# A change to a kernel

A Trainium2 kernel in raw Bass for eight cores. Each change is traced through the code before it is run; then its result is given, and at the end why.

## The inputs

From the reference program:

~~~python
kernel_name = 'mk_conv_preact_d2_conv_nchw1024_ae31a1'
~~~

The reference program's inputs, by name, type and shape, before any split over the cores:

~~~text
x: float32 [128, 1024, 14, 14]
L1_conv_w1: float32 [256, 1024, 1, 1]
L1_conv_w2: float32 [256, 256, 3, 3]
L1_conv_w3: float32 [1024, 256, 1, 1]
L1_conv_g1: float32 [256]
L1_conv_b1: float32 [256]
L1_conv_m1: float32 [256]
L1_conv_v1: float32 [256]
L1_conv_g2: float32 [256]
L1_conv_b2: float32 [256]
L1_conv_m2: float32 [256]
L1_conv_v2: float32 [256]
L1_conv_g3: float32 [1024]
L1_conv_b3: float32 [1024]
L1_conv_m3: float32 [1024]
L1_conv_v3: float32 [1024]
~~~

## The kernel

This version passes the check below. Parts that the changes do not touch are left out, as marked.

~~~python
from contextlib import ExitStack
import concourse.bass as bass
from concourse import mybir
F32 = mybir.dt.float32
F32R = mybir.dt.float32r
ALU = mybir.AluOpType
ACT = mybir.ActivationFunctionType
CORES = 8
P = 128
SIDE = 14
S = SIDE * SIDE
C = 1024
CJ = C // P
MID = 256
MC = MID // P
S1 = S - P
TAPS = 9
POINTS = 4
TILES = SIDE // 2
HALF = TILES * 2 * SIDE
SLOTS = 5
ZB = 4
BANKS = 4
ROW = 2 * SIDE
WARM_UPS = 12, 10
GROUP_PARTS = 4
GN_EPS = 1e-5
BN_EPS = 1e-5
W1, W2, W3 = CJ * MID, MC * TAPS * MID, MC * C
BN_COLS = MC + MC + CJ
BN_LAST = 2 * MC
STAT_PIECES = 4
TO_POINTS = 1, 2, 0, 3
OF_POINTS = 0, 2, 3, 1
CONSTS = S + S1 + P
def build(nc, x, weights, bn, identity, consts, out):
# ... lines 37 to 40 left out
    with ExitStack() as ctx:
        def sb(name, shape, dt=F32):
            return ctx.enter_context(nc.sbuf_tensor(name, shape, dt))
        def sem(name):
            return ctx.enter_context(nc.semaphore(name))
# ... lines 46 to 93 left out
        conv_ps = [ctx.enter_context(nc.psum_tensor(f"conv_ps{b}", [P, 512], F32)) for b in range(BANKS)]
        gram_ps = [ctx.enter_context(nc.psum_tensor(f"gram_ps{s}", [P, 512], F32)) for s in range(2)]
        corner_ps = ctx.enter_context(nc.psum_tensor("corner_ps", [P, 512], F32))
        stat_ps = ctx.enter_context(nc.psum_tensor("stat_ps", [P, 512], F32))
# ... lines 98 to 117 left out
        def fa_of(n):
            return fa_second if n == 1 else fa
        def f_signals(norm, n, half=1):
            if n >= 2:
                return n + 3
            return 2 * n + half + 1 if norm == 0 else n + 2 * half + 1
        def f_js(n, half):
            return slice(half * CJ // 2, (half + 1) * CJ // 2) if n < 2 else slice(0, CJ)
        def centered_ready(norm, n):
            by_scalar, by_vector = centered[norm], centered_by_vector[norm]
            if norm == 0:
                return (by_vector, n) if 1 <= n <= 2 else (by_scalar, 1 if n == 0 else n - 1)
            return (by_vector, n) if n else (by_scalar, 1)
        def corner_of(n):
            return conv_ps[BANKS - 1] if n == 1 else corner_ps
        PRODUCTS = ((0, 0), (0, 1), (1, 0))
        x_loaded = [[sem(f"x_loaded{i}{s}") for s in range(2)] for i in range(SLOTS)]
# ... lines 135 to 194 left out
        def valid(j):
            return 0 <= j < pairs
        def after(eng, s, value):
            if value > 0:
                eng.wait_ge(s, value)
        def bank_of(stage, m):
            return (0, 2, 3, 1)[m % BANKS] if stage == 3 else m
        def uses_of(t, stage, m):
            if stage == 1:
                return 3 * t
            return 3 * t + 1 + m // BANKS if m % BANKS in (0, 3) else 2 * t + m // BANKS
        def points_at(m, point):
            bank = conv_ps[(2 if m == 0 else 0) + (point in (0, 3))]
            half = HALF * (point in (2, 3))
            return bank[:, half:half + HALF]
        block = ctx.enter_context(nc.Block())
        @block.sync
        def _(sp):
            def load(n):
                slot, s = n // 2 % SLOTS, n % 2
                sp.dma_start(x_ring[:, slot, s].rearrange("p j n -> p (j n)"), x_rows[n]
                             ).then_inc(x_loaded[slot][s], 16)
# ... lines 217 to 239 left out
            def store(t, half, parts=2, part=None):
                part = half if part is None else part
                js = slice(part * CJ // parts, (part + 1) * CJ // parts)
                sp.wait_ge(added, CJ * t + js.stop)
                sp.dma_start(out_pairs[t][:, :, js.start * S:js.stop * S],
                             x_ring[:, t % SLOTS, :, js].rearrange("p s j n -> p s (j n)")
                             ).then_inc(stored[half][t % SLOTS], 16)
# ... lines 247 to 263 left out
        def _(pool):
            nc.gpsimd.memset(ones[:, :], 1.0).then_inc(ones_done, 1)
            def u_terms_of(t):
                pool.wait_ge(scale_done[1], t + 1)
                pool.wait_ge(neg_mean_done[1], t + 1)
                after(pool, u_done, 2 * t)
                slot = t % SLOTS
                nc.gpsimd.tensor_tensor(u_scale[:, :], scale[1][:, slot], ones[:, 0:1].to_broadcast([P, 2]), ALU.add)
                nc.gpsimd.tensor_tensor(u_mean[:, :], neg_mean[0][:, slot], neg_mean[1][:, slot], ALU.add
                                        ).then_inc(u_terms, 1)
                pool.wait_ge(u_terms, 2 * t + 1)
                nc.gpsimd.tensor_tensor(u_shift[:, :, :], bn_shift[:, BN_LAST:].unsqueeze(1).to_broadcast([P, 2, CJ]),
                                        u_mean[:, :].unsqueeze(2).to_broadcast([P, 2, CJ]), ALU.subtract
                                        ).then_inc(u_terms, 1)
            def u_of(n):
                pool.wait_ge(u_terms, 2 * (n // 2) + 2)
                pool.wait_ge(f_lo[1], f_signals(1, n))
                at = x_ring[:, n // 2 % SLOTS, n % 2]
                for j in range(CJ):
                    last = nc.gpsimd.tensor_scalar(at[:, j], at[:, j], u_scale[:, n % 2:n % 2 + 1],
                                                   u_shift[:, n % 2, j:j + 1], ALU.mult, ALU.add)
                last.then_inc(u_done, 1)
            def w2_points_of(k):
                if k == 0:
                    pool.wait_ge(w2_loaded, 16)
                else:
                    pool.wait_ge(w2_points, 3)
                for dx in range(3):
# ... lines 292 to 300 left out
            def w2_lo_of():
                k = 1
                pool.wait_ge(w2_hi, k + 1)
                for lo, raw, hi in ((w2_parts[1][:, k, 0:3], w2_raw[:, k], w2_parts[0][:, k, 0:3]),
                                    (w2_parts[1][:, k, 3:4], all_rows[:, k:k + 1], w2_parts[0][:, k, 3:4])):
                    last = nc.gpsimd.tensor_tensor(lo.rearrange("p i d o -> p (i d o)"), raw.rearrange("p i n -> p (i n)"),
                                                   hi.rearrange("p i d o -> p (i d o)").bitcast(F32), ALU.subtract)
                last.then_inc(w2_lo[1], 1)
# ... lines 309 to 350 left out
        def _(act):
            def root_var(n, j):
                act.wait_ge(var_done[n], j + 1)
                nc.scalar.activation(std[n][:, :], var[n][:, :], ACT.Sqrt).then_inc(std_done[n], 1)
            def center(norm, n):
                act.wait_ge(neg_mean_done[norm], n // 2 + 1)
                at = x_ring[:, n // 2 % SLOTS, n % 2]
                nc.scalar.activation(at, at, ACT.Identity, bias=neg_mean[norm][:, n // 2 % SLOTS, n % 2:n % 2 + 1]
                                     ).then_inc(centered[norm], 1)
            def f1_hi_of(n, half=1):
                act.wait_ge(*centered_ready(0, n))
                act.wait_ge(scale_done[0], n // 2 + 1)
                after(act, gram_done, n if n >= 3 else n - 1)
                js = f_js(n, half)
                nc.scalar.activation(fa_of(n)[:, js, 0], x_ring[:, n // 2 % SLOTS, n % 2, js], ACT.Identity,
                                     scale=scale[0][:, n // 2 % SLOTS, n % 2:n % 2 + 1]).then_inc(f_hi[0], 1)
            def f2_hi_of(n, half=1):
                act.wait_ge(*centered_ready(1, n))
                act.wait_ge(scale_done[1], n // 2 + 1)
                if n >= 2:
                    act.wait_ge(filled[bank_of(1, 1)], uses_of(n // 2 - 1, 1, 1) + 1)
                js = f_js(n, half)
                nc.scalar.activation(fb_hi[:, n % 2, js], x_ring[:, n // 2 % SLOTS, n % 2, js], ACT.Identity,
                                     scale=scale[1][:, n // 2 % SLOTS, n % 2:n % 2 + 1]).then_inc(f_hi[1], 1)
            def copy_hl(n):
                act.wait_ge(diag_done, n + 1)
                after(act, clamped, n - 1)
                nc.scalar.activation(hl0[:, n % 2], gram_ps[n % 2][:, S:2 * S], ACT.Copy)
                nc.scalar.activation(hl1[:, n % 2], corner_of(n)[0:S1, S1:S1 + S], ACT.Copy).then_inc(hl_copied, 1)
            def root_d(n):
                s = n % 2
                act.wait_ge(clamped, n + 1)
                nc.scalar.activation(d0[:, s], d0[:, s], ACT.Sqrt, bias=sq0[:, s:s + 1], scale=-1.0)
                nc.scalar.activation(d1[:, s], d1[:, s], ACT.Sqrt, bias=sq1[:, s:s + 1], scale=-1.0
                                     ).then_inc(rooted, 1)
            def square_of_x1(n):
                s = n % 2
                act.wait_ge(x1_done, n + 1)
                after(act, group_summed[1], n // 2)
                after(act, moments_done[1], n)
                nc.scalar.activation(square_dump[:, :, :], x_ring[:, n // 2 % SLOTS, s], ACT.Square,
                                     scale=(CJ * S) ** -0.5, accum_out=moments[1][:, s, 1:2]
                                     ).then_inc(moments_done[1], 1)
            def gain_of(n):
                s = n % 2
                act.wait_ge(m_spread, n + 1)
                after(act, x1_done, n - 1)
                nc.scalar.activation(gain[:, s], gram_ps[s][:, 0:S], ACT.Identity, bias=1.0,
                                     scale=scale[0][:, n // 2 % SLOTS, s:s + 1]).then_inc(gain_done, 1)
            def square1(t, m):
                bank, uses = bank_of(1, m), uses_of(t, 1, m)
                act.wait_ge(filled[bank], uses + 1)
                if t == 0 and m == 0:
                    act.wait_ge(bn_chain, 9)
                    act.wait_ge(h1_edges, 1)
                after(act, v_made, 2 * (t - 1) + m + 1)
                rows = h1[:, m, 1:SIDE + 1].rearrange("p y c -> p (y c)")
                nc.scalar.activation(rows.rearrange("p (n s) -> p s n", s=2),
                                     conv_ps[bank][:, 0:2 * S].rearrange("p (s n) -> p s n", s=2),
                                     ACT.Square, bias=1.0).then_inc(squared[bank], 1)
                act.wait_ge(squared[bank], uses + 1)
                nc.scalar.activation(rows, rows, ACT.Identity, bias=bn_shift[:, m:m + 1],
                                     scale=bn_scale[:, m:m + 1]).then_inc(affine[0], 1)
            def v_hi_of(t, k):
                act.wait_ge(v_made, 2 * t + k + 1)
                after(act, points_03, 2 * t)
                nc.scalar.activation(v_parts[:, k, 0], v_raw[:, k], ACT.Copy).then_inc(v_hi, 1)
            def copy_point_2(t, m):
                act.wait_ge(points_12, 2 * t + m + 1)
                after(act, sums_12, 2 * t + m)
                nc.scalar.activation(point_2[:, :], points_at(m, 2), ACT.Copy).then_inc(point_2_copied, 1)
            def square2(t, m):
                act.wait_ge(rows_done, 2 * t + m + 1)
                nc.scalar.activation(z[:, m], z[:, m], ACT.Square, bias=1.0).then_inc(squared_2, 1)
                act.wait_ge(squared_2, 2 * t + m + 1)
                nc.scalar.activation(z[:, m], z[:, m], ACT.Identity, bias=bn_shift[:, MC + m:MC + m + 1],
                                     scale=bn_scale[:, MC + m:MC + m + 1]).then_inc(affine[1], 1)
            def h_hi_of(t, m):
                act.wait_ge(affine[1], 2 * t + m + 1)
                after(act, filled[bank_of(3, CJ - 1)], uses_of(t - 1, 3, CJ - 1) + 1 if t else 0)
                nc.scalar.activation(h_parts[:, 0, m], z[:, m], ACT.Copy).then_inc(h_hi, 1)
            def square3(t, j):
                bank, uses = bank_of(3, j), uses_of(t, 3, j)
                act.wait_ge(filled[bank], uses + 1)
                if 2 <= j < 4:
                    act.wait_ge(h_lo, 2 * t + j - 1)
                else:
                    after(act, added, CJ * t + j - 3)
                nc.scalar.activation(z[:, (j + 2) % ZB].rearrange("p (s n) -> p s n", s=2),
                                     conv_ps[bank][:, 0:2 * S].rearrange("p (n s) -> p s n", s=2),
                                     ACT.Square, bias=1.0).then_inc(squared[bank], 1)
            def w3_hi_of():
                act.wait_ge(w3_loaded, 16)
                act.wait_ge(gram_done, 2)
                nc.scalar.activation(w3_parts[0].rearrange("p k j o -> p (k j o)"), w3_raw, ACT.Copy
                                     ).then_inc(w3_hi, 1)
            def step(t):
                b, e = valid(t + 1), valid(t + 2)
                n, n_next = 2 * t + 2, 2 * t + 4
                if b:
                    copy_hl(n)
                    f1_hi_of(n + 1)
                square1(t, 0)
                v_hi_of(t, 0)
                square1(t, 1)
                if b:
                    root_d(n)
                v_hi_of(t, 1)
                if b:
                    copy_hl(n + 1)
                if t == 0:
                    w3_hi_of()
                if e:
                    root_var(0, t + 2)
                    center(0, n_next)
                if b:
                    gain_of(n)
                    root_d(n + 1)
                if e:
                    f1_hi_of(n_next)
                if b:
                    square_of_x1(n)
                copy_point_2(t, 0)
                square2(t, 0)
                h_hi_of(t, 0)
                if b:
                    gain_of(n + 1)
                if e:
                    center(0, n_next + 1)
                if b:
                    square_of_x1(n + 1)
                copy_point_2(t, 1)
                square2(t, 1)
                h_hi_of(t, 1)
                if b:
                    root_var(1, t + 1)
                    f2_hi_of(n)
                if not e:
                    square3(t, 0)
                if b:
                    f2_hi_of(n + 1)
                for j in range(0 if e else 1, CJ):
                    square3(t, j)
            def w2_hi_of(k):
                act.wait_ge(w2_points, 3 * k + 3)
                nc.scalar.activation(w2_parts[0][:, k, 0:3].rearrange("p i d o -> p (i d o)"),
                                     w2_raw[:, k].rearrange("p i n -> p (i n)"), ACT.Copy)
                nc.scalar.activation(w2_parts[0][:, k, 3].rearrange("p d o -> p (d o)"), all_rows[:, k], ACT.Copy
                                     ).then_inc(w2_hi, 1)
            act.wait_ge(bn_chain, 1)
            nc.scalar.activation(bn_std[:, :], bn_in[:, 3, :], ACT.Sqrt).then_inc(bn_std_done, 1)
            root_var(0, 0)
            center(0, 0)
            for n in range(2):
                for half in range(2):
                    f1_hi_of(n, half)
            act.wait_ge(w1_loaded, 16)
            nc.scalar.activation(w1_parts[0][:, :, :], w1_raw.rearrange("p (j o) -> p j o", j=CJ), ACT.Copy
                                 ).then_inc(w1_hi, 1)
            copy_hl(0)
            copy_hl(1)
            root_d(0)
            root_d(1)
            gain_of(0)
            gain_of(1)
            w2_hi_of(0)
            square_of_x1(0)
            square_of_x1(1)
            root_var(0, 1)
            root_var(1, 0)
            center(1, 0)
            for half in range(2):
                f2_hi_of(0, half)
                f2_hi_of(1, half)
            f1_hi_of(2)
            w2_hi_of(1)
            center(0, 3)
            for t in range(pairs):
                step(t)
        @block.vector
        def _(dve):
            def batchnorm():
                dve.wait_ge(bn_std_done, 1)
                nc.vector.reciprocal(bn_std[:, :], bn_std[:, :]).then_inc(bn_chain, 1)
                dve.wait_ge(bn_chain, 2)
                nc.vector.tensor_tensor(bn_scale[:, :], bn_in[:, 3, :], bn_std[:, :], ALU.mult).then_inc(bn_chain, 1)
                dve.wait_ge(bn_chain, 3)
                nc.vector.tensor_tensor(bn_scale[:, :], bn_scale[:, :], bn_std[:, :], ALU.mult).then_inc(bn_chain, 1)
                dve.wait_ge(bn_chain, 4)
                nc.vector.tensor_scalar(bn_scale[:, :], bn_scale[:, :], -0.5, 1.5, ALU.mult, ALU.add
                                        ).then_inc(bn_chain, 1)
                dve.wait_ge(bn_chain, 5)
                nc.vector.tensor_tensor(bn_std[:, :], bn_scale[:, :], bn_std[:, :], ALU.mult).then_inc(bn_chain, 1)
                dve.wait_ge(bn_chain, 6)
                nc.vector.tensor_tensor(bn_scale[:, :], bn_in[:, 0, :], bn_std[:, :], ALU.mult).then_inc(bn_chain, 1)
                dve.wait_ge(bn_chain, 7)
                nc.vector.tensor_tensor(bn_shift[:, :], bn_in[:, 2, :], bn_scale[:, :], ALU.mult).then_inc(bn_chain, 1)
                dve.wait_ge(bn_chain, 8)
                nc.vector.tensor_tensor(bn_shift[:, :], bn_in[:, 1, :], bn_shift[:, :], ALU.subtract).then_inc(bn_chain, 1)
            def stat_pieces(n, which=range(STAT_PIECES)):
                slot, s = n // 2 % SLOTS, n % 2
                row = x_ring[:, slot, s].rearrange("p (a j) n -> p a (j n)", a=STAT_PIECES)
                for a in which:
                    if n < 2 and a == 0:
                        dve.wait_ge(x_half_loaded[s], 16)
                    elif a == 0 or n < 2 and a == STAT_PIECES // 2:
                        dve.wait_ge(x_loaded[slot][s], 16 * (n // 2 // SLOTS) + 16)
                    last = nc.vector.bn_stats(pieces[:, s, a, :], row[:, a])
                if which[-1] == STAT_PIECES - 1:
                    last.then_inc(pieces_done, 1)
            def moments_of(j):
                dve.wait_ge(pieces_done, 2 * j + 2)
                for s in range(2):
                    last = nc.vector.bn_aggr(moments[0][:, s, :], pieces[:, s].rearrange("p a e -> p (a e)"))
                last.then_inc(moments_chain, 1)
                dve.wait_ge(moments_chain, 2 * j + 1)
                nc.vector.tensor_tensor(mean_sq[0][:, :], moments[0][:, :, 0], moments[0][:, :, 0], ALU.mult
                                        ).then_inc(moments_chain, 1)
                dve.wait_ge(moments_chain, 2 * j + 2)
                nc.vector.tensor_tensor(moments[0][:, :, 1], moments[0][:, :, 1], mean_sq[0][:, :], ALU.add
                                        ).then_inc(moments_done[0], 1)
            def x1_of(n):
                s = n % 2
                dve.wait_ge(gain_done, n + 1)
                after(dve, group_summed[1], n // 2)
                at = x_ring[:, n // 2 % SLOTS, s]
                nc.vector.tensor_tensor_reduce(out=at, in0=at, in1=gain[:, s].unsqueeze(1).to_broadcast([P, CJ, S]),
                                               scale=1.0, scalar=0.0, op0=ALU.mult, op1=ALU.add,
                                               accum_out=moments[1][:, s, 0:1]).then_inc(x1_done, 1)
            def group_var(n, j):
                dve.wait_ge(group_summed[n], j + 1)
                nc.vector.tensor_copy(group[n][:, :, :].rearrange("p s e -> p (s e)"), stat_ps[:, 4 * n:4 * n + 4]
                                      ).then_inc(var_chain[n], 1)
                dve.wait_ge(var_chain[n], 3 * j + 1)
                share = 1.0 if n == 0 else 1.0 / (CJ * S)
                nc.vector.tensor_scalar(neg_mean[n][:, j % SLOTS], group[n][:, :, 0], -share, None, ALU.mult
                                        ).then_inc(neg_mean_done[n], 1)
                nc.vector.scalar_tensor_tensor(mean_sq[n][:, :], group[n][:, :, 0], share * share, group[n][:, :, 0],
                                               ALU.mult, ALU.mult).then_inc(var_chain[n], 1)
                dve.wait_ge(var_chain[n], 3 * j + 2)
                nc.vector.tensor_tensor(var[n][:, :], group[n][:, :, 1], mean_sq[n][:, :], ALU.subtract
                                        ).then_inc(var_chain[n], 1)
                dve.wait_ge(var_chain[n], 3 * j + 3)
                nc.vector.tensor_scalar(var[n][:, :], var[n][:, :], 0.0, GN_EPS, ALU.max, ALU.add
                                        ).then_inc(var_done[n], 1)
            def scale_of(n, j):
                dve.wait_ge(std_done[n], j + 1)
                nc.vector.reciprocal(rec[n][:, :], std[n][:, :]).then_inc(scale_chain[n], 1)
                dve.wait_ge(scale_chain[n], 4 * j + 1)
                nc.vector.tensor_tensor(mean_sq[n][:, :], var[n][:, :], rec[n][:, :], ALU.mult
                                        ).then_inc(scale_chain[n], 1)
                dve.wait_ge(scale_chain[n], 4 * j + 2)
                nc.vector.tensor_tensor(mean_sq[n][:, :], mean_sq[n][:, :], rec[n][:, :], ALU.mult
                                        ).then_inc(scale_chain[n], 1)
                dve.wait_ge(scale_chain[n], 4 * j + 3)
                nc.vector.tensor_scalar(mean_sq[n][:, :], mean_sq[n][:, :], -0.5, 1.5, ALU.mult, ALU.add
                                        ).then_inc(scale_chain[n], 1)
                dve.wait_ge(scale_chain[n], 4 * j + 4)
                nc.vector.tensor_tensor(scale[n][:, j % SLOTS], mean_sq[n][:, :], rec[n][:, :], ALU.mult
                                        ).then_inc(scale_done[n], 1)
            def f_lo_of(norm, n, half=1):
                slot, s = n // 2 % SLOTS, n % 2
                js = f_js(n, half)
                if norm == 0:
                    hi, lo = fa_of(n)[:, js, 0], fa_of(n)[:, js, 1]
                else:
                    hi, lo = fb_hi[:, s, js], fb_lo[:, s, js]
                dve.wait_ge(f_hi[norm], f_signals(norm, n, half))
                nc.vector.scalar_tensor_tensor(lo, x_ring[:, slot, s, js], scale[norm][:, slot, s:s + 1], hi.bitcast(F32),
                                               ALU.mult, ALU.subtract).then_inc(f_lo[norm], 1)
            def diag_of(n):
                s = n % 2
                dve.wait_ge(gram_done, n + 1)
                after(dve, diag_done, n)
                nc.vector.tensor_tensor_reduce(
                    out=dump0[:, :, :], in0=gram_ps[s][:, 0:2 * S].rearrange("p (a n) -> p a n", a=2)[:, :, 0:P],
                    in1=eye_once_twice[:, :, :].bitcast(F32),
                    scale=1.0, scalar=0.0, op0=ALU.mult, op1=ALU.add, accum_out=sq0[:, s:s + 1])
                nc.vector.tensor_tensor_reduce(
                    out=dump1[:, :, :], in0=corner_of(n)[0:S1, 0:2 * S].rearrange("p (a n) -> p a n", a=2)[:, :, 0:S1],
                    in1=eye_once_twice[0:S1, :, 0:S1].bitcast(F32),
                    scale=1.0, scalar=0.0, op0=ALU.mult, op1=ALU.add, accum_out=sq1[:, s:s + 1]
                    ).then_inc(diag_done, 1)
            def clamp(n):
                s = n % 2
                dve.wait_ge(hl_copied, n + 1)
                dve.wait_ge(rows_added, n + 1)
                nc.vector.tensor_tensor(d0[:, s], gram_ps[s][:, 0:S], hl0[:, s].bitcast(F32), ALU.add)
                nc.vector.tensor_tensor(d1[:, s], corner_of(n)[0:S1, 0:S1], hl1[:, s, P:S].bitcast(F32), ALU.add
                                        ).then_inc(clamp_chain, 1)
                dve.wait_ge(clamp_chain, n + 1)
                nc.vector.tensor_scalar(d0[:, s], d0[:, s], 2.0, sq0[:, s:s + 1], ALU.mult, ALU.min)
                nc.vector.tensor_scalar(d1[:, s], d1[:, s], 2.0, sq1[:, s:s + 1], ALU.mult, ALU.min
                                        ).then_inc(clamped, 1)
            def damp(n):
                s = n % 2
                dve.wait_ge(rooted, n + 1)
                nc.vector.tensor_tensor_reduce(out=d0[:, s], in0=d0[:, s], in1=dist0, scale=1.0, scalar=0.0,
                                               op0=ALU.mult, op1=ALU.add, accum_out=sum0[:, s:s + 1])
                nc.vector.tensor_tensor(d1[:, s], d1[:, s], dist1, ALU.mult).then_inc(damped, 1)
            def new_m(n):
                s = n % 2
                dve.wait_ge(sums_done, n + 1)
                others = gram_ps[s][0:S1, S:S + 1]
                nc.vector.reciprocal(rec0[:, s:s + 1], sum0[:, s:s + 1])
                nc.vector.reciprocal(rec1[:, s:s + 1], others).then_inc(m_chain, 1)
                dve.wait_ge(m_chain, n + 1)
                nc.vector.tensor_scalar(m0[:, s:s + 1], sum0[:, s:s + 1], 1.0 / S, rec0[:, s:s + 1], ALU.mult, ALU.mult)
                nc.vector.tensor_scalar(m1[:, s:s + 1], others, 1.0 / S, rec1[:, s:s + 1], ALU.mult, ALU.mult
                                        ).then_inc(m_done, 1)
            def v_lo_of(t, k):
                dve.wait_ge(v_hi, 2 * t + k + 1)
                nc.vector.tensor_tensor(v_parts[:, k, 1], v_raw[:, k], v_parts[:, k, 0].bitcast(F32), ALU.subtract
                                        ).then_inc(v_lo, 1)
            def rows_of(t, m):
                y = z[:, m].rearrange("p (y two c) -> p two y c", two=2, c=ROW)
                def tiles(ap):
                    return ap.rearrange("p (y c) -> p y c", c=ROW)
                dve.wait_ge(point_2_copied, 2 * t + m + 1)
                nc.vector.tensor_tensor(y[:, 0], tiles(points_at(m, 1)), tiles(point_2[:, :]), ALU.add)
                nc.vector.tensor_tensor(y[:, 1], tiles(points_at(m, 1)), tiles(point_2[:, :]), ALU.subtract
                                        ).then_inc(sums_12, 1)
                dve.wait_ge(sums_12, 2 * t + m + 1)
                dve.wait_ge(points_03, 2 * t + m + 1)
                nc.vector.scalar_tensor_tensor(y[:, 0], y[:, 0], 0.5, tiles(points_at(m, 0)), ALU.mult, ALU.add)
                nc.vector.scalar_tensor_tensor(y[:, 1], y[:, 1], 0.5, tiles(points_at(m, 3)), ALU.mult, ALU.subtract
                                               ).then_inc(rows_done, 1)
            def h_lo_of(t, m):
                dve.wait_ge(h_hi, 2 * t + m + 1)
                nc.vector.tensor_tensor(h_parts[:, 1, m], z[:, m], h_parts[:, 0, m].bitcast(F32),
                                        ALU.subtract).then_inc(h_lo, 1)
            def add_last(t, j):
                if j == 0:
                    dve.wait_ge(u_done, 2 * t + 2)
                dve.wait_ge(squared[bank_of(3, j)], uses_of(t, 3, j) + 1)
                at = x_ring[:, t % SLOTS, :, j]
                nc.vector.scalar_tensor_tensor(at, z[:, (j + 2) % ZB].rearrange("p (s n) -> p s n", s=2),
                                               bn_scale[:, BN_LAST + j:BN_LAST + j + 1], at,
                                               ALU.mult, ALU.add).then_inc(added, 1)
            def step(t):
                b, e = valid(t + 1), valid(t + 2)
                n, n_next = 2 * t + 2, 2 * t + 4
                if b:
                    diag_of(n)
                if e:
                    stat_pieces(n_next)
                if b:
                    f_lo_of(0, n + 1)
                if e:
                    stat_pieces(n_next + 1)
                v_lo_of(t, 0)
                if e:
                    moments_of(t + 2)
                if b:
                    clamp(n)
                    damp(n)
                v_lo_of(t, 1)
                if b:
                    diag_of(n + 1)
                if e:
                    group_var(0, t + 2)
                if b:
                    new_m(n)
                if e:
                    scale_of(0, t + 2)
                if b:
                    clamp(n + 1)
                    damp(n + 1)
                    x1_of(n)
                rows_of(t, 0)
                if b:
                    new_m(n + 1)
                h_lo_of(t, 0)
                if e:
                    f_lo_of(0, n_next)
                if b:
                    x1_of(n + 1)
                rows_of(t, 1)
                if b:
                    group_var(1, t + 1)
                h_lo_of(t, 1)
                if b:
                    center(1, n)
                    scale_of(1, t + 1)
                    center(1, n + 1)
                    f_lo_of(1, n)
                add_last(t, 0)
                if b:
                    f_lo_of(1, n + 1)
                for j in range(1, CJ):
                    add_last(t, j)
            def center(norm, n):
                slot, s = n // 2 % SLOTS, n % 2
                dve.wait_ge(neg_mean_done[norm], n // 2 + 1)
                at = x_ring[:, slot, s]
                nc.vector.tensor_scalar(at, at, neg_mean[norm][:, slot, s:s + 1], None, ALU.add
                                        ).then_inc(centered_by_vector[norm], 1)
            def w2_lo_of():
                k = 0
                dve.wait_ge(w2_hi, k + 1)
                for lo, raw, hi in ((w2_parts[1][:, k, 0:3], w2_raw[:, k], w2_parts[0][:, k, 0:3]),
                                    (w2_parts[1][:, k, 3:4], all_rows[:, k:k + 1], w2_parts[0][:, k, 3:4])):
                    last = nc.vector.tensor_tensor(lo.rearrange("p i d o -> p (i d o)"), raw.rearrange("p i n -> p (i n)"),
                                                   hi.rearrange("p i d o -> p (i d o)").bitcast(F32), ALU.subtract)
                last.then_inc(w2_lo[0], 1)
            dve.wait_ge(bn_loaded, 16)
            nc.vector.tensor_scalar_add(bn_in[:, 3, :], bn_in[:, 3, :], BN_EPS).then_inc(bn_chain, 1)
            batchnorm()
            stat_pieces(0)
            stat_pieces(1)
            moments_of(0)
            group_var(0, 0)
            scale_of(0, 0)
            center(0, 1)
            dve.wait_ge(eye_loaded, 16)
            nc.vector.tensor_copy(eye, eye_raw)
            nc.vector.tensor_scalar(eye_once_twice[:, 1], eye_raw, 2.0, None, ALU.mult)
            nc.vector.tensor_scalar(minus_half_eye[:, :], eye_raw, -0.5, None, ALU.mult).then_inc(eye_done, 1)
            for n in range(2):
                for half in range(2):
                    f_lo_of(0, n, half)
            stat_pieces(2, range(0, 2))
            diag_of(0)
            stat_pieces(2, range(2, 4))
            diag_of(1)
            clamp(0)
            stat_pieces(3, range(0, 1))
            clamp(1)
            dve.wait_ge(const_loaded, 16)
            damp(0)
            stat_pieces(3, range(1, 2))
            damp(1)
            new_m(0)
            new_m(1)
            stat_pieces(3, range(2, 4))
            x1_of(0)
            x1_of(1)
            moments_of(1)
            group_var(0, 1)
            group_var(1, 0)
            center(1, 1)
            scale_of(1, 0)
            scale_of(0, 1)
            center(0, 2)
            for half in range(2):
                f_lo_of(1, 0, half)
                f_lo_of(1, 1, half)
            f_lo_of(0, 2)
            w2_lo_of()
            for t in range(pairs):
                step(t)
        @block.tensor
        def _(pe):
            def gram(n):
                s, f = n % 2, fa_of(n)
                after(pe, gain_done, n - 1)
                for c in range(CJ):
                    if c == 0 or n < 2 and c == CJ // 2:
                        pe.wait_ge(f_lo[0], f_signals(0, n, 2 * c // CJ if n < 2 else 1))
                    nc.tensor.matmul(gram_ps[s][:, 0:2 * S], f[:, c, 0, 0:P], f[:, c].rearrange("p a n -> p (a n)"),
                                     start=c == 0, stop=False, skip_group_check=True)
                after(pe, clamped, n if n >= 3 else n - 1)
                for c in range(CJ):
                    last = nc.tensor.matmul(corner_of(n)[0:S1, 0:S1 + S], f[:, c, 0, P:S],
                                            f[:, c].rearrange("p a n -> p (a n)")[:, P:2 * S],
                                            start=c == 0, stop=False, skip_group_check=True)
                last.then_inc(gram_done, 1)
            def spread_pixels(n, of0, of1, by, start):
                s = n % 2
                nc.tensor.matmul(gram_ps[s][:, 0:P], of0[:, s:s + 1].to_broadcast([P, P]), by, start=start, stop=False,
                                 skip_group_check=True)
                return nc.tensor.matmul(gram_ps[s][:, P:S], of1[:, s:s + 1].to_broadcast([S1, P]), by[0:S1, 0:S1],
                                        start=False, stop=True, skip_group_check=True)
            def add_rows(n):
                s = n % 2
                pe.wait_ge(diag_done, n + 1)
                pe.wait_ge(hl_copied, n + 1)
                nc.tensor.matmul(gram_ps[s][:, 0:P], hl0[:, s, 0:P], eye, start=False, stop=False,
                                 skip_group_check=True)
                nc.tensor.matmul(gram_ps[s][:, P:S], hl1[:, s, 0:P], eye[0:S1, 0:S1], start=False, stop=False,
                                 skip_group_check=True)
                nc.tensor.matmul(corner_of(n)[0:S1, 0:S1], hl1[:, s, P:S], eye[0:S1, 0:S1], start=False, stop=False,
                                 skip_group_check=True)
                spread_pixels(n, sq0, sq1, minus_half_eye[:, :], start=False)
                nc.tensor.matmul(corner_of(n)[0:S1, 0:S1], sq1[:, s:s + 1].to_broadcast([S1, S1]),
                                 minus_half_eye[0:S1, 0:S1], start=False, stop=True, skip_group_check=True
                                 ).then_inc(rows_added, 1)
            def sum_rows(n):
                s = n % 2
                pe.wait_ge(damped, n + 1)
                nc.tensor.matmul(gram_ps[s][0:S1, S:S + 1], d0[:, s, P:S], ones[:, :], start=True, stop=False)
                nc.tensor.matmul(gram_ps[s][0:S1, S:S + 1], d1[:, s], ones[0:S1, :], start=False, stop=True
                                 ).then_inc(sums_done, 1)
            def spread_m(n):
                pe.wait_ge(m_done, n + 1)
                spread_pixels(n, m0, m1, eye.bitcast(F32), start=True).then_inc(m_spread, 1)
            last_summed = []
            def sum_group(n, j):
                pe.wait_ge(moments_done[n], j + 1 if n == 0 else 2 * j + 2)
                if last_summed:
                    norm, pair = last_summed.pop()
                    pe.wait_ge(var_chain[norm], 3 * pair + 1)
                last_summed.append((n, j))
                nc.tensor.matmul(stat_ps[:, 4 * n:4 * n + 4], group_mean,
                                 moments[n][:, :, :].rearrange("p s e -> p (s e)"),
                                 start=True, stop=True).then_inc(group_summed[n], 1)
            def conv1(t, m):
                bank = bank_of(1, m)
                if t == 0 and m == 0:
                    pe.wait_ge(w1_lo, 1)
                after(pe, squared[bank], uses_of(t, 1, m))
                for part in range(2):
                    if m == 0 and (t == 0 or part == 0):
                        pe.wait_ge(f_hi[1], f_signals(1, 2 * t + 1, part if t == 0 else 1))
                    for w in range(2):
                        for j in range(part * CJ // 2, (part + 1) * CJ // 2):
                            nc.tensor.matmul(conv_ps[bank][:, 0:2 * S], w1[w][:, j, m * P:(m + 1) * P], fb[0][:, :, j],
                                             start=(j == 0 and w == 0), stop=False)
                for j in range(CJ):
                    if m == 0 and (j == 0 or t == 0 and j == CJ // 2):
                        pe.wait_ge(f_lo[1], f_signals(1, 2 * t + 1, 2 * j // CJ if t == 0 else 1))
                    last = nc.tensor.matmul(conv_ps[bank][:, 0:2 * S], w1[0][:, j, m * P:(m + 1) * P], fb[1][:, :, j],
                                            start=False, stop=(j == CJ - 1))
                last.then_inc(filled[bank], 1)
            def conv2(t, m, k, points):
                if t == 0 and m == 0 and 1 in points:
                    pe.wait_ge(w2_lo[k], 1)
                if k == 0 and 1 in points:
                    if m == 0:
                        after(pe, squared[bank_of(3, 5)], uses_of(t, 3, 1))
                        after(pe, squared[bank_of(3, 6)], uses_of(t, 3, 2))
                    else:
                        for bank in range(2):
                            pe.wait_ge(squared[bank], uses_of(t, 1, bank) + 1)
                if m == 0 and 1 in points:
                    pe.wait_ge(v_lo, 2 * t + k + 1)
                for point in points:
                    at, of = TO_POINTS.index(point), OF_POINTS.index(point)
                    for dx in (1, 0, 2):
                        left, right = max(1 - dx, 0), SIDE - max(dx - 1, 0)
                        to = points_at(m, point).rearrange("p (y c) -> p y c", c=ROW)[:, :, 2 * left:2 * right]
                        for i, (w, f) in enumerate(PRODUCTS):
                            v = v_parts[:, k, f, at].rearrange("p (y c) -> p y c", c=ROW)
                            last = nc.tensor.matmul(to, w2[w][:, k, of, dx, m * P:(m + 1) * P],
                                                    v[:, :, 2 * (left + dx - 1):2 * (right + dx - 1)],
                                                    start=(k == 0 and point in (1, 0) and dx == 1 and i == 0),
                                                    stop=(k == MC - 1 and dx == 2 and i == 2),
                                                    skip_group_check=True)
                    if k == MC - 1 and point in (2, 3):
                        last.then_inc(points_12 if point == 2 else points_03, 1)
            def conv3(t, j, inputs=range(MC)):
                bank = bank_of(3, j)
                if t == 0 and j == 0 and 0 in inputs:
                    pe.wait_ge(w3_lo, 1)
                if 0 in inputs:
                    if j < BANKS:
                        pe.wait_ge(sums_12 if bank in (0, 2) else rows_done, 2 * t + (2 if bank in (0, 1) else 1))
                    else:
                        pe.wait_ge(squared[bank], uses_of(t, 3, j))
                for k in inputs:
                    if j == 0:
                        pe.wait_ge(h_lo, 2 * t + k + 1)
                    for i, (w, f) in enumerate(PRODUCTS):
                        last = nc.tensor.matmul(conv_ps[bank][:, 0:2 * S], w3[w][:, k, j], h2[f][:, k],
                                                start=(k == 0 and i == 0), stop=(k == MC - 1 and i == 2))
                if MC - 1 in inputs:
                    last.then_inc(filled[bank], 1)
            def warm_up(times):
                for _ in range(times):
                    nc.tensor.matmul(conv_ps[0][:, 0:P], group_mean, group_mean, start=True, stop=True)
            def step(t):
                b, e = valid(t + 1), valid(t + 2)
                n, n_next = 2 * t + 2, 2 * t + 4
                conv1(t, 0)
                if t == 0:
                    gram(n)
                conv1(t, 1)
                if b:
                    add_rows(n)
                    gram(n + 1)
                if e:
                    sum_group(0, t + 2)
                conv2(t, 0, 0, (1, 2))
                if b:
                    sum_rows(n)
                conv2(t, 0, 0, (0, 3))
                if b:
                    spread_m(n)
                    add_rows(n + 1)
                conv2(t, 0, 1, (1, 2))
                conv2(t, 0, 1, (0, 3))
                if b:
                    sum_rows(n + 1)
                conv2(t, 1, 0, (1, 2))
                conv2(t, 1, 1, (1, 2))
                if b:
                    spread_m(n + 1)
                conv2(t, 1, 0, (0, 3))
                if b:
                    sum_group(1, t + 1)
                conv2(t, 1, 1, (0, 3))
                for j in range(BANKS - 1):
                    conv3(t, j, inputs=[0])
                if e:
                    gram(n_next)
                conv3(t, BANKS - 1, inputs=[0])
                for j in range(BANKS):
                    conv3(t, j, inputs=[1])
                for j in range(BANKS, CJ):
                    conv3(t, j)
            pe.wait_ge(group_mean_loaded, 16)
            sum_group(0, 0)
            warm_up(WARM_UPS[0])
            pe.wait_ge(eye_done, 1)
            gram(0)
            gram(1)
            add_rows(0)
            add_rows(1)
            pe.wait_ge(ones_done, 1)
            sum_rows(0)
            sum_rows(1)
            spread_m(0)
            spread_m(1)
            sum_group(0, 1)
            sum_group(1, 0)
            warm_up(WARM_UPS[1])
            for t in range(pairs):
                step(t)
def constants():
    import numpy as np
    at = np.stack(np.meshgrid(np.arange(SIDE), np.arange(SIDE), indexing="ij")).reshape(2, -1)
    d2 = ((at[:, :, None] - at[:, None, :]) ** 2).sum(0).astype(np.float32)
    dist = np.exp(-d2 / np.float32(2.0 * (0.15 * SIDE) ** 2)).astype(np.float32)
    table = np.zeros((P, CONSTS), np.float32)
    table[:, 0:S] = dist[0:P]
    table[0:S1, S:S + S1] = dist[P:, P:]
    p = np.arange(P) // GROUP_PARTS
    table[:, S + S1:] = (p[:, None] == p[None, :]) / np.float32(GROUP_PARTS)
    return table
def laid_out(inputs):
    import numpy as np
    a = {k: np.asarray(v) for k, v in inputs.items()}
    w1 = a["L1_conv_w1"].reshape(MID, P, CJ).transpose(1, 2, 0).reshape(P, W1)
    w2 = a["L1_conv_w2"].reshape(MID, MC, P, TAPS).transpose(2, 1, 3, 0).reshape(P, W2)
    w3 = a["L1_conv_w3"].reshape(P, CJ, MC, P).transpose(3, 2, 1, 0).reshape(P, W3)
    bn = []
    for what in "gbmv":
        cols = [a[f"L1_conv_{what}{i}"].reshape(MC, P).T for i in (1, 2)]
        bn.append(np.concatenate(cols + [a[f"L1_conv_{what}3"].reshape(P, CJ)], axis=1))
    return {
        "x": np.ascontiguousarray(a["x"]),
        "weights": np.ascontiguousarray(np.concatenate([w1, w2, w3], axis=1)),
        "bn": np.ascontiguousarray(np.stack(bn, axis=1)),
        "identity": np.eye(P, dtype=np.float32),
        "consts": constants(),
    }
def kernel(**inputs):
    import numpy as np
    import concourse.bacc as bacc
    from concourse.bass_utils import run_bass_kernel_spmd
    nc = bacc.Bacc("TRN2", target_bir_lowering=False, num_devices=CORES, dynamic_dma_scratch_size=1024)
    whole = laid_out(inputs)
    share = whole["x"].shape[0] // CORES
    shares = [dict(whole, x=whole["x"][c * share:(c + 1) * share]) for c in range(CORES)]
    args = [nc.dram_tensor(n, a.shape, F32, kind="ExternalInput").ap() for n, a in shares[0].items()]
    out = nc.dram_tensor("out", shares[0]["x"].shape, F32, kind="ExternalOutput").ap()
# ... lines 1017 to 1020 left out
~~~

## The check

Each version is built for the chip and then run in the instruction-level simulator with its race detector on. The run must end, and the outputs must be finite and agree with the reference within bounds. A version can fail by a data race, a semaphore race, a deadlock, NaN or inf, wrong values, a read of memory that it has not written, or a refusal by the build. The simulator fills memory that was never written with NaN and refuses most reads of bytes that still belong to an earlier tile.

## Change 1, to the kernel above

~~~diff
--- before.py
+++ after.py
@@ -447,49 +447,54 @@
             def step(t):
                 b, e = valid(t + 1), valid(t + 2)
                 n, n_next = 2 * t + 2, 2 * t + 4
-                if b:
+                square1(t, 0)
+                if b and t == 0:
                     copy_hl(n)
                     f1_hi_of(n + 1)
-                square1(t, 0)
+                if b:
+                    root_d(n)
                 v_hi_of(t, 0)
+                if b:
+                    copy_hl(n + 1)
                 square1(t, 1)
                 if b:
-                    root_d(n)
+                    gain_of(n)
+                if e:
+                    root_var(0, t + 2)
                 v_hi_of(t, 1)
                 if b:
-                    copy_hl(n + 1)
+                    square_of_x1(n)
+                    root_d(n + 1)
                 if t == 0:
                     w3_hi_of()
                 if e:
-                    root_var(0, t + 2)
                     center(0, n_next)
-                if b:
-                    gain_of(n)
-                    root_d(n + 1)
+                copy_point_2(t, 0)
+                if b:
+                    gain_of(n + 1)
                 if e:
                     f1_hi_of(n_next)
-                if b:
-                    square_of_x1(n)
-                copy_point_2(t, 0)
                 square2(t, 0)
                 h_hi_of(t, 0)
                 if b:
-                    gain_of(n + 1)
-                if e:
-                    center(0, n_next + 1)
-                if b:
                     square_of_x1(n + 1)
+                    root_var(1, t + 1)
                 copy_point_2(t, 1)
+                if b:
+                    f2_hi_of(n)
                 square2(t, 1)
                 h_hi_of(t, 1)
                 if b:
-                    root_var(1, t + 1)
-                    f2_hi_of(n)
-                if not e:
-                    square3(t, 0)
-                if b:
                     f2_hi_of(n + 1)
-                for j in range(0 if e else 1, CJ):
+                square3(t, 0)
+                if e:
+                    center(0, n_next + 1)
+                square3(t, 1)
+                square3(t, 2)
+                if e:
+                    f1_hi_of(n_next + 1)
+                    copy_hl(n_next)
+                for j in range(3, CJ):
                     square3(t, j)
             def w2_hi_of(k):
                 act.wait_ge(w2_points, 3 * k + 3)
@@ -690,54 +695,55 @@
             def step(t):
                 b, e = valid(t + 1), valid(t + 2)
                 n, n_next = 2 * t + 2, 2 * t + 4
-                if b:
+                if b and t == 0:
                     diag_of(n)
+                    f_lo_of(0, n + 1)
                 if e:
                     stat_pieces(n_next)
-                if b:
-                    f_lo_of(0, n + 1)
-                if e:
-                    stat_pieces(n_next + 1)
-                v_lo_of(t, 0)
-                if e:
-                    moments_of(t + 2)
                 if b:
                     clamp(n)
                     damp(n)
-                v_lo_of(t, 1)
-                if b:
                     diag_of(n + 1)
                 if e:
-                    group_var(0, t + 2)
+                    stat_pieces(n_next + 1)
                 if b:
                     new_m(n)
-                if e:
-                    scale_of(0, t + 2)
-                if b:
+                v_lo_of(t, 0)
+                if e:
+                    moments_of(t + 2)
+                if b:
+                    x1_of(n)
                     clamp(n + 1)
                     damp(n + 1)
-                    x1_of(n)
+                if e:
+                    group_var(0, t + 2)
+                v_lo_of(t, 1)
+                if e:
+                    scale_of(0, t + 2)
+                if b:
+                    new_m(n + 1)
+                    x1_of(n + 1)
                 rows_of(t, 0)
-                if b:
-                    new_m(n + 1)
+                if e:
+                    f_lo_of(0, n_next)
                 h_lo_of(t, 0)
-                if e:
-                    f_lo_of(0, n_next)
-                if b:
-                    x1_of(n + 1)
-                rows_of(t, 1)
                 if b:
                     group_var(1, t + 1)
-                h_lo_of(t, 1)
-                if b:
                     center(1, n)
                     scale_of(1, t + 1)
                     center(1, n + 1)
                     f_lo_of(1, n)
+                rows_of(t, 1)
+                h_lo_of(t, 1)
+                if e:
+                    diag_of(n_next)
+                if b:
+                    f_lo_of(1, n + 1)
                 add_last(t, 0)
-                if b:
-                    f_lo_of(1, n + 1)
-                for j in range(1, CJ):
+                add_last(t, 1)
+                if e:
+                    f_lo_of(0, n_next + 1)
+                for j in range(2, CJ):
                     add_last(t, j)
             def center(norm, n):
                 slot, s = n // 2 % SLOTS, n % 2
@@ -924,30 +930,30 @@
                 conv1(t, 0)
                 if t == 0:
                     gram(n)
-                conv1(t, 1)
                 if b:
                     add_rows(n)
                     gram(n + 1)
-                if e:
-                    sum_group(0, t + 2)
+                conv1(t, 1)
+                if b:
+                    sum_rows(n)
                 conv2(t, 0, 0, (1, 2))
-                if b:
-                    sum_rows(n)
-                conv2(t, 0, 0, (0, 3))
                 if b:
                     spread_m(n)
                     add_rows(n + 1)
+                if e:
+                    sum_group(0, t + 2)
+                conv2(t, 0, 0, (0, 3))
                 conv2(t, 0, 1, (1, 2))
+                if b:
+                    sum_rows(n + 1)
                 conv2(t, 0, 1, (0, 3))
                 if b:
-                    sum_rows(n + 1)
+                    spread_m(n + 1)
                 conv2(t, 1, 0, (1, 2))
                 conv2(t, 1, 1, (1, 2))
                 if b:
-                    spread_m(n + 1)
+                    sum_group(1, t + 1)
                 conv2(t, 1, 0, (0, 3))
-                if b:
-                    sum_group(1, t + 1)
                 conv2(t, 1, 1, (0, 3))
                 for j in range(BANKS - 1):
                     conv3(t, j, inputs=[0])
~~~

### Trace

1. The diff, hunk by hunk.
- Scalar `step`: `square1(t, 0)` moves to the front. `copy_hl(n)` and `f1_hi_of(n + 1)` stay there only at t = 0, and later pairs get them as `f1_hi_of(n_next + 1)` and `copy_hl(n_next)` between `square3(t, 2)` and `square3(t, 3)`. `root_d`, `copy_hl(n + 1)`, `gain_of`, `root_var`, `square_of_x1`, `center` and `f2_hi_of` change places (semaphores `clamped`, `rooted`, `hl_copied`, `gain_done`, `var_done`, `std_done`).
- Vector `step`: `diag_of(n)` and `f_lo_of(0, n + 1)` get the same t = 0 guard, with later copies near `add_last`. `clamp`, `damp`, `new_m`, `x1_of`, `group_var`, `scale_of`, `center` and `f_lo_of(1, ...)` move (`rows_added`, `rooted`, `damped`, `group_summed`, `var_done`).
- Tensor `step`: `add_rows(n)` and `gram(n + 1)` come before `conv1(t, 1)`. `sum_rows`, `spread_m`, `add_rows(n + 1)` and both `sum_group` calls move around `conv2` (`gram_ps`, `corner_ps`, `stat_ps`, `conv_ps`).

2. Semaphore values entering t = 0. The prologue runs `diag_of`, `copy_hl`, `clamp` and `root_d` for images 0 and 1, so `diag_done`, `hl_copied`, `clamped` and `rooted` are each 2. It runs `group_var(0, 0)` and `group_var(0, 1)`, so `var_done[0]` is 2. The first step has n = 2 and n_next = 4.

3. Can the opening of t = 0 get through? Tensor runs `conv1(0, 0)` and then `gram(2)`, whose `clamped` wait is n - 1 = 1 and whose `f_lo[0]` wait is `f_signals(0, 2)` = 5. The prologue gives `f_lo[0]` four halves plus `f_lo_of(0, 2)`, which is 5. `gram_done` becomes 3. Vector runs `diag_of(2)`, so `diag_done` is 3. Scalar runs `square1(0, 0)` and `copy_hl(2)`, so `hl_copied` is 3. `f1_hi_of(3)` needs `centered[0]` at 2, given by `center(0, 0)` and `center(0, 3)`, and `gram_done` at 3. It raises `f_hi[0]` to 6, and `f_lo_of(0, 3)` follows. This part moves.

4. Does `gram(3)` stand behind something that needs it? `add_rows(2)` has `diag_done` 3 and `hl_copied` 3, so `rows_added` becomes 3. `clamp(2)` then gives `clamped` = 3. `gram(3)` waits for `after(pe, clamped, n if n >= 3 else n - 1)`, which is 3, before it writes `corner_ps`. Scalar `root_d(2)` takes `clamped` 3 and gives `rooted` 3, so vector `damp(2)` passes. No cycle here, and the clamp wait also keeps the new corner product off the old one's readers.

5. Next, the middle of t = 0. Scalar does `v_hi_of(0, 0)`, which needs `v_made` 1. The line that makes v is left out; the former order also had this call after `square1(t, 0)` and before `square1(t, 1)`. Then `copy_hl(3)` takes `diag_done` 4 from vector's `diag_of(3)`, whose `gram_done` 4 comes from `gram(3)`. `square1(0, 1)` takes `filled[1]` from `conv1(0, 1)`, which stands after `gram(3)` and waits for nothing later.

6. Is the moved `spread_m(2)` reachable? `sum_rows(2)` needs `damped` 3, given by `damp(2)`. Vector `new_m(2)` gives `m_done` 3, then `v_lo_of(0, 0)` gives `v_lo` 1. `conv2(0, 0, 0, (1, 2))` needs `v_lo` 1 and, at t = 0, no `squared` count because `uses_of(0, 3, 1)` is 0. `spread_m(2)` then raises `m_spread` to 3, and scalar `gain_of(2)` raises `gain_done` to 3. Vector `x1_of(2)` passes. That closes in good order.

7. `add_rows(3)` has `diag_done` 4 and `hl_copied` 4, so `rows_added` is 4. `sum_group(0, 2)` needs `moments_done[0]` at 3; `moments_of(2)` stands before `x1_of(2)` on vector. Its earlier summing, pair (1, 0), was read by `group_var(1, 0)`, so `var_chain[1]` is past 1. `group_summed[0]` can reach 3. Vector reaches `clamp(3)`, takes `hl_copied` 4 and `rows_added` 4, and gives `clamped` 4.

8. What follows on vector? The new lines are `clamp(n + 1)`, `damp(n + 1)`, and then `if e: group_var(0, t + 2)`. `damp(3)` begins with `dve.wait_ge(rooted, n + 1)`, that is `rooted` >= 4. Only scalar's `root_d` increments `rooted`; it is 3 after `root_d(2)`, so `root_d(3)` must run.

9. Where is `root_d(3)` on scalar? The new order is `square1(t, 1)`, `gain_of(n)`, `if e: root_var(0, t + 2)`, `v_hi_of(t, 1)`, `square_of_x1(n)`, `root_d(n + 1)`. `root_var(0, 2)` begins with `act.wait_ge(var_done[n], j + 1)`, that is `var_done[0]` >= 3. Only `group_var(0, j)` increments `var_done[0]`, and it is 2. The third increment is the last line of `group_var(0, 2)`, which vector has after `damp(3)`.

10. Could either queue pass its blocked wait? These waits sit in each engine's own instruction stream, and the Trainium skill's PSUM page says that the scalar and vector queues are strict FIFO. So scalar stops at `root_var(0, 2)` waiting for vector's `group_var(0, 2)`, and vector stops at `damp(3)` waiting for scalar's `root_d(3)`. Before the change, vector had `group_var(0, t + 2)` ahead of `clamp(n + 1)` and `damp(n + 1)`, so scalar's `root_var` before `root_d(n + 1)` was satisfied.

11. Is `e` true at t = 0? It is `valid(t + 2)`, so `pairs` must be at least 3. The line that sets `pairs` is left out. The ring has `SLOTS = 5`, and loads count `16 * (n // 2 // SLOTS) + 16`, which caters for pairs past the ring's length. The prologue already handles two pairs, and the `e` branches exist for a third. With any third pair the cycle is met in the first step, whatever the timing.

12. Remaining places, briefly. Moving `group_var(1, t + 1)` before `rows_of(t, 1)` needs `sum_group(1, t + 1)`, which now stands before `conv2(t, 1, 0, (0, 3))`. It needs `square_of_x1(n + 1)`, which scalar has before `copy_point_2(t, 1)`, so that order is consistent. The late `copy_hl(n_next)` needs `diag_of(n_next)` after `gram(n_next)`, which tensor runs within `conv3`. Neither is reached before the stall.

13. Weighing. The scalar and vector streams hold a two-wait cycle at t = 0: `rooted` 4 needs `var_done[0]` 3, and `var_done[0]` 3 needs `damp(3)` past `rooted` 4. It does not depend on schedule, and nothing earlier in the trace shows a race or a bad value. The forecast is a hang in the first step.

Verdict before the run: it deadlocks (chance of passing: 3 in 100).

### Result

The version deadlocked.

~~~text
DeadlockException: Deadlock detected!
simulate(): machine quiescent with 55 timeline(s) still parked — deadlock:
  core 0 I-1620: parked on SemWait { wait: SyncWait { sync_type: semaphore, id: 175, ant_name: Some("rooted"), wait_mode: sem_ge_imm, wait_value: Some(4), wait_reg: None }, receive_overhead_ns: 7 }
  core 0 I-213: parked on SemWait { wait: SyncWait { sync_type: semaphore, id: 134, ant_name: Some("w3_hi_done"), wait_mode: sem_ge_imm, wait_value: Some(1), wait_reg: None }, receive_overhead_ns: 35 }
[cut]
~~~

## Trying a fix

Steps 8 and 9 found this fault: the parked `rooted` wait for 4 is `damp(3)`'s. The parked `w3_hi_done` wait is downstream, since scalar's `w3_hi_of()` follows the stuck `root_var(0, 2)`. Scalar must issue `root_d(n + 1)` before waiting for `group_var(0, t + 2)`; vector's new order then stands.

~~~diff
--- before.py
+++ after.py
@@ -460,6 +460,4 @@
                 if b:
                     gain_of(n)
-                if e:
-                    root_var(0, t + 2)
                 v_hi_of(t, 1)
                 if b:
@@ -469,4 +467,5 @@
                     w3_hi_of()
                 if e:
+                    root_var(0, t + 2)
                     center(0, n_next)
                 copy_point_2(t, 0)
~~~

`root_d(3)` now needs only `clamped` 4, so `damp(3)` passes, `group_var(0, 2)` raises `var_done[0]` to 3 and `root_var(0, 2)` runs before `scale_of(0, 2)` and `center(0, 4)` need it. The later printed waits, including the early `diag_of(4)`, `f1_hi_of(5)` and `copy_hl(4)`, close in order over the three streams. The remaining risk is a buffer alias or a Pool or sync order in the left-out lines. Chance of passing: 86 in 100.

The patched version passed the check.

The run confirms that no deadlock or race is left in the simulator; the patched version was not run on a chip. The patch cures the cycle and gives up `root_var` ahead of `v_hi_of(t, 1)`. Moving vector's `group_var(0, t + 2)` back before `clamp(n + 1)` would also break the cycle; that version was not run. The forecast is wrong that `center(0, 4)` needs `root_var(0, 2)`: it waits for `neg_mean_done[norm]`. Tying `w3_hi_done` to `w3_hi_of()` guesses at a left-out line.

## Why change 1 failed

Each engine runs its own stream in order, so a wait may not stand ahead of a call that its own signal depends on through another engine. Before the change, vector's `group_var(0, t + 2)` stood ahead of `clamp(n + 1)` and `damp(n + 1)`, which protected scalar's early `root_var`. A chip would hang too (not run): the debugging page of the Trainium skill lists an unsatisfiable set of semaphore waits as a cause of hangs.

The trace in hindsight. The verdict before the run was right, and steps 8 to 10 decided it; they hold.

Step 5 left the writer of v to omitted lines. Step 11 left `pairs` open; the stall settles that `e` held at t = 0, since without `e` that `root_var` would not be issued. The orders step 12 closed, for `group_var(1, t + 1)` and the late `copy_hl(n_next)`, lie past the stall; the patched version keeps them as the change made them and passes.

To carry over. When calls are reordered in several engines' streams at once, list for each wait in those streams the call that raises its semaphore, since a wait that stayed in place can be caught by a signal that moved. Check that neither that call nor what precedes it on its own engine needs anything behind the wait, directly or through other engines.
